# A change to a kernel

A Trainium2 kernel in raw Bass. Each change is traced through the code before it is run; then its result is given, and at the end why.

## The inputs

From the reference program:

~~~python
kernel_name = 'mk_flamingo_gated_d1_seqx_r8_32e749'
~~~

The reference program's inputs, by name, type and shape:

~~~text
x: float32 [16, 256, 128]
ctx_1024: float32 [16, 64, 128]
mask_1x1xSxS2_ik0: int32 [1, 1, 256, 64]
g_xattn: float32 [1]
g_ffn: float32 [1]
L0_xattn_wq: float32 [128, 128]
L0_xattn_bq: float32 [128]
L0_xattn_wk: float32 [128, 128]
L0_xattn_bk: float32 [128]
L0_xattn_wv: float32 [128, 128]
L0_xattn_bv: float32 [128]
L0_xattn_wo: float32 [128, 128]
L0_xattn_bo: float32 [128]
L0_ffn_router_w: float32 [128, 8]
L0_ffn_router_b: float32 [8]
L0_ffn_w1: float32 [8, 128, 1024]
L0_ffn_b1: float32 [8, 1024]
L0_ffn_w2: float32 [8, 512, 128]
L0_ffn_b2: float32 [8, 128]
~~~

## The kernel

This version passes the check below. Parts that the changes do not touch are left out, as marked.

~~~python
from contextlib import ExitStack
import concourse.bass as bass
from concourse import mybir
ALU = mybir.AluOpType
ACT = mybir.ActivationFunctionType
AX = mybir.AxisListType
F32 = mybir.dt.float32
F32R = mybir.dt.float32r
BF16 = mybir.dt.bfloat16
I32 = mybir.dt.int32
P = 128
MASKED = -(2.0 ** 100)
def need(eng, sem, value):
    if isinstance(value, int) and value <= 0:
        return
    eng.wait_ge(sem, value)
def gated_xattn_moe(nc, x, ctx_in, mask, g_xattn, g_ffn, wq, bq, wk, bk, wv, bv, wo, bo,
                    router_w, router_b, w1, b1, w2, b2, out):
    B, S, D = x.shape
    C = ctx_in.shape[1]
    H = 16
    DK = D // H
    E = router_w.shape[1]
    F2 = w1.shape[2]
    F = F2 // 2
    FB = F // P
    TB = S // P
    T = B * TB
    N = B * S
    G = 4
    HG = H // G
    SLOT = P // G
    H2 = H // 2
    PAIRS = H // 2
# ... lines 35 to 37 left out
    CT = T // CH
    FP = B // 2
    ROW = 2 * D + 8
    REGION = N + P
    FT = T + E - 1
    SPARE = FT - T
# ... lines 44 to 59 stand in the diff
            return stack.enter_context(nc.sbuf_tensor("sb_" + name, shape, dt))
        def sem(name):
            return stack.enter_context(nc.semaphore(name))
        ident = sb("ident", [P, P])
        identb = sb("identb", [P, P], BF16)
        before = sb("before", [P, P], BF16)
        ones_b = sb("ones_b", [P, P], BF16)
# ... lines 67 to 73 stand in the diff
        region0 = sb("region0", [P, E])
        region_int = sb("region_int", [P, E], I32)
        region_first = sb("region_first", [P, E])
        minus_half = sb("minus_half", [P, CT])
        pad_rows = sb("pad_rows", [P, ROW])
        w_q = sb("w_q", [P, D])
# ... lines 80 to 82 left out
        w_o = sb("w_o", [P, D])
        w_r = sb("w_r", [P, E])
        b_q = sb("b_q", [P, 1])
        b_k = sb("b_k", [P, 1])
        b_v = sb("b_v", [P, 1])
        b_vb = sb("b_vb", [P, P])
        b_o = sb("b_o", [P, D])
        bo_g = sb("bo_g", [P, D])
        b_r = sb("b_r", [P, E])
        gates = sb("gates", [P, 2])
# ... lines 93 to 95 left out
        b2_g = sb("b2_g", [P, E, D])
        b1_in_rows = sb("b1_in_rows", [E * F2 // P, P])
        b1T = sb("b1T", [P, E, F2 // P])
        xr = sb("xr", [P, T, ROW])
        ctx_sb = sb("ctx_sb", [P, B // 2, D])
        early = sb("early", [P, 4096])
        k4 = sb("k4", [P, B, HG, C])
        k8 = sb("k8", [P, B, H2, C], BF16)
        v_st = sb("v_st", [P, B, G, 64])
# ... lines 105 to 113 stand in the diff
        nmr1 = sb("nmr1", [P, T])
        neg1 = sb("neg1", [P, CT])
        ve1 = sb("ve1", [P, CT])
# ... lines 117 to 124 stand in the diff
        hold = sb("hold", [1, 1])
        st2 = sb("st2", [P, TB, 6])
# ... lines 127 to 148 left out
        r_sum = sb("r_sum", [1, FT])
        tile_expert = sb("tile_expert", [1, FT], I32)
# ... lines 151 to 157 stand in the diff
        fr = early[:, 2048:2048 + NR * ROW].rearrange("p (k r) -> p k r", k=NR)
        pT_flat = pT[:, :, :, :].rearrange("p q a s -> p q (a s)")
        pT_all = pT[:, :, :, :].rearrange("p q a s -> p (q a s)")
        kT = pT_all[:, 0:B * C].rearrange("p (b c) -> p b c", c=C)
        tile_i = pT_all[0:1, 1536:1536 + FT * E].bitcast(I32).rearrange("p (t e) -> p t e", e=E)
        steps_i = oT[0:1, 0:E * T].bitcast(I32).rearrange("p (e t) -> p e t", t=T)
# ... lines 164 to 170 stand in the diff
        fxT = h2T[:, :, 0:P]
        sig, hid = pT_flat[:, 0:2, :], pT_flat[:, 2:4, :]
# ... lines 173 to 175 left out
        psA = bank("A", 2)
        psB = [bank(f"B{g}") for g in range(G)]
# ... lines 178 to 197 stand in the diff
        a_psum, a_max, shift_hi, shift_ready, shift_psum, sm_ready = (
            sem(n) for n in ("a_psum", "a_max", "shift_hi", "shift_ready", "shift_psum", "sm_ready"))
        b_psum, p_ready, pv_done, inv_ready, o_ready = (
            sem(n) for n in ("b_psum", "p_ready", "pv_done", "inv_ready", "o_ready"))
        wo_psum, xb_ready, x2_ready, st2_done, mv2_ready, rstd2_ready, h_ready = (
            sem(n) for n in ("wo_psum", "xb_ready", "x2_ready", "st2_done", "mv2_ready", "rstd2_ready", "h_ready"))
        sigmoid_set = sem("sigmoid_set")
        t2_psum, t2_evac, lg_psum, lg_ready = (sem(n) for n in ("t2_psum", "t2_evac", "lg_psum", "lg_ready"))
        route_dve, onehot_ready, rank_psum, rank_read, region_ready, pos_ready, scattered = (
            sem(n) for n in ("route_dve", "onehot_ready", "rank_psum", "rank_read", "region_ready", "pos_ready", "scattered"))
        table_dve, table_ready, pad_ready, padded = (
# ... lines 209 to 220 left out
        FIRST, LAST = -2, B + 3
# ... lines 222 to 225 left out
        def has(b):
            return 0 <= b < B
        block = stack.enter_context(nc.Block())
        @block.sync
        def _(sp):
            sp.dma_start(ctx_sb[:, :, :], ctx_in.rearrange("(a b) k d -> (b k) a d", b=2)).then_inc(ctx_sem, 16)
            sp.dma_start(w_k[:, :], wk).then_inc(wk_sem, 16)
            xv = x.rearrange("b (t p) d -> p (b t) d", p=P)
            for c in range(CH):
# ... lines 235 to 240 stand in the diff
                             w1.rearrange("e d f -> d e f")[:, i * n:(i + 1) * n, :]).then_inc(w_big, 16)
                sp.dma_start(w_2[:, i * n:(i + 1) * n, :, :],
                             w2.rearrange("e (k p) d -> p e k d", p=P)[:, i * n:(i + 1) * n, :, :])\
                    .then_inc(w_big, 16)
            sp.wait_ge(const_pool, CONSTANTS)
# ... lines 246 to 256 stand in the diff
            def fetch(u, k):
                need(sp, stored[k], 16 * u)
                r = sp.value_load(tile_row[0:1, bass.ds(NR * u + k, 1)], min_val=0, max_val=ROWS - P)
                sp.dma_start(fr[:, k, :], routed[bass.ds(r, P), :]).then_inc(row_in[k], 16)
# ... lines 261 to 263 left out
        def _(pool):
# ... lines 265 to 286 left out
            def rstd(c):
                t0, t1 = c * CT, (c + 1) * CT
                pool.wait_ge(stats_done, 2 * CT * (c + 1))
                need(pool, rstd_ready, 2 * c)
                pool.tensor_scalar(neg1[:, :], mv1[:, t0:t1, 0], -1.0, None, ALU.mult).then_inc(rstd_step, 1)
                pool.tensor_scalar(ve1[:, :], mv1[:, t0:t1, 1], EPS, None, ALU.add).then_inc(rstd_step, 1)
                pool.wait_ge(rstd_step, 2 * c + 2)
# ... lines 294 to 314 stand in the diff
                b = t // TB
                pool.wait_ge(pos_ready, routed_by[b] + 1)
                pool.wait_ge(h_ready, t + 1)
                pool.wait_ge(const_pool, CONSTANTS)
                pool.indirect_dma_start(
                    routed[:, :], bass.IndirectOffsetOnAxis(ap=pos[:, t:t + 1], axis=0),
                    xr[:, t, :], None, bounds_check=ROWS - 1, oob_is_err=True).then_inc(scattered, 16)
            def rstd_2(b):
                par = b % 2
                pool.wait_ge(mv2_ready, TB * (b + 1))
                need(pool, h_ready, TB * (b - 1))
                need(pool, rstd2_ready, 2 * b)
                pool.tensor_scalar(neg2[:, :], mv2[:, par, :, 0], -1.0, None, ALU.mult).then_inc(rstd2_step, 1)
                pool.tensor_scalar(ve2[:, :], mv2[:, par, :, 1], EPS, None, ALU.add).then_inc(rstd2_step, 1)
                pool.wait_ge(rstd2_step, 2 * b + 2)
                pool.tensor_tensor(rstd2[:, par, :], ve2[:, :], minus_half[:, 0:TB], ALU.pow).then_inc(rstd2_ready, 1)
# ... lines 331 to 349 stand in the diff
                    pool.tensor_scalar(b2_g[:, :, :].rearrange("p e d -> p (e d)"),
                                       b2_g[:, :, :].rearrange("p e d -> p (e d)"), tanh_g[:, 1:2], None, ALU.mult)\
                        .then_inc(b2_ready, 1)
            while sent < T:
                scatter(sent)
                sent += 1
# ... lines 356 to 378 left out
        def _(act):
            act.dma_start(mask_i[:, :, :], mask.rearrange("a b (t p) c -> p (a b t) c", p=P)).then_inc(mask_sem, 16)
# ... lines 381 to 395 stand in the diff
                for half in range(2):
                    r0 = C * half
                    act.activation(v_st[r0:r0 + C, 4 * c:4 * c + 4, :, 16:48]
                                   .rearrange("p b g (k h d) -> p (b g) k h d", h=2, d=DK)[:, :, :, half, :],
                                   psB[c][r0:r0 + C, :].rearrange("p (n k h d) -> p n k h d", k=2, h=2, d=DK)
                                   [:, :, :, half, :], ACT.Copy).then_inc(v_ready, 1)
            def normalize(j):
                act.wait_ge(rstd_ready, 2 * (j // 2) + 2)
                need(act, t_psum, j - 1)
                for k in range(1, 4, 2):
                    t = 4 * j + k
                    act.activation(xh[:, j % 2, k, :], xr[:, t, 0:D], ACT.Identity, bias=nmr1[:, t:t + 1],
                                   scale=rstd1[:, t:t + 1]).then_inc(xh_act, 1)
            def turn_out(j):
                act.wait_ge(t_psum, j + 1)
# ... lines 411 to 429 stand in the diff
                    keys8(j + 1)
                if j >= 2 and j < 6:
                    values_in(j - 2)
# ... lines 433 to 439 stand in the diff
                for g in range(G):
                    act.wait_ge(b_psum, G * i + g + 1)
                    act.activation(pT[:, g, :, :].rearrange("p a s -> p (a s)"), psB[g][:, :], ACT.Exp, scale=SCALE)\
                        .then_inc(p_ready, 1)
            def norm2(b):
                par = b % 2
                act.wait_ge(rstd2_ready, 2 * b + 2)
                for k in range(TB):
                    t = TB * b + k
                    act.activation(xr[:, t, D:2 * D], xr[:, t, 0:D], ACT.Identity, bias=nmr2[:, par, k:k + 1],
                                   scale=rstd2[:, par, k:k + 1]).then_inc(h_ready, 1)
            def logits_out(b):
                act.wait_ge(lg_psum, b + 1)
                act.activation(lg_raw[:, TB * b:TB * (b + 1), :].rearrange("p t e -> p (t e)"), psB[0][:, 0:TB * E], ACT.Copy)\
                    .then_inc(lg_ready, 1)
            def turn2_out(b):
                act.wait_ge(t2_psum, b + 1)
                need(act, lg_psum, b - 1)
                act.activation(h2T[:, b % 2, :], psB[1][:, 0:S], ACT.Copy).then_inc(t2_evac, 1)
# ... lines 459 to 484 stand in the diff
                need(act, a_psum2, t - 1)
                act.activation(fxT[:, k, :], psB[2 + k][:, 0:P], ACT.Copy).then_inc(fx_ready, 1)
            def gates_of(t):
# ... lines 488 to 490 left out
                for f in range(FB):
                    act.activation(sig[:, k, f * P:(f + 1) * P], gate_bank(k)[:, f * P:(f + 1) * P], ACT.Sigmoid,
                                   bias=b1T[:, bass.ds(e, 1), FB + f:FB + f + 1].rearrange("p o f -> p (o f)"))\
# ... lines 494 to 502 left out
        def _(dve):
# ... lines 504 to 506 left out
            for k in range(2):
                for half in range(2):
                    c0 = 32 - 16 * k + DK * half
                    dve.memset(v_one[C * half:C * half + C, c0:c0 + DK], 1.0).then_inc(v_zero, 1)
            dve.wait_ge(const_pool, IDENT)
            dve.tensor_copy(identb[:, :], ident[:, :]).then_inc(const_dve, 1)
            dve.tensor_reduce(head_of_row[:, :], ident[:, :].rearrange("p (h d) -> p h d", d=DK), AX.X, ALU.add)\
                .then_inc(const_dve, 1)
            dve.wait_ge(const_dve, 2)
            dve.tensor_reduce(head4[:, :], head_of_row[:, :].rearrange("p (g h) -> p h g", h=HG), AX.X, ALU.add)\
# ... lines 517 to 535 stand in the diff
                for k in range(CT):
                    dve.bn_stats(stats[:, k, :], xr[:, c * CT + k, 0:D]).then_inc(stats_done, 1)
                dve.wait_ge(stats_done, 2 * CT * c + CT)
# ... lines 539 to 597 stand in the diff
            queries(7)
            dve.wait_ge(const_pool, CONSTANTS)
            dve.tensor_copy(rev_expert[:, :], rev_int[:, :]).then_inc(const_dve, 1)
            dve.tensor_copy(region0[:, :], region_int[:, :]).then_inc(const_dve, 1)
# ... lines 602 to 608 stand in the diff
                dve.reciprocal(inv[:, :], psO[:, S:2 * S]).then_inc(inv_ready, 1)
                dve.wait_ge(inv_ready, b + 1)
                need(dve, wo_psum, b)
                dve.tensor_tensor(oT[:, :], psO[:, 0:S], inv[:, :], ALU.mult).then_inc(o_ready, 1)
# ... lines 613 to 623 left out
            def statistics2(b):
                dve.wait_ge(x2_ready, b + 1)
                for k in range(TB):
                    dve.bn_stats(st2[:, k, :], xr[:, TB * b + k, 0:D]).then_inc(st2_done, 1)
            def moments2(b):
                dve.wait_ge(st2_done, TB * (b + 1))
                need(dve, rstd2_ready, 2 * (b - 1))
                for k in range(TB):
                    dve.bn_aggr(mv2[:, b % 2, k, :], st2[:, k, :]).then_inc(mv2_ready, 1)
# ... lines 633 to 643 stand in the diff
                t0, t1 = b0 * TB, b_end * TB
                nt = t1 - t0
                r = 7 * n
                dve.wait_ge(lg_ready, b_end)
                dve.tensor_tensor(lg[:, 0:nt, :], lg_raw[:, t0:t1, :], b_r[:, None, :].to_broadcast([P, nt, E]), ALU.add)\
                    .then_inc(route_dve, 1)
                dve.wait_ge(route_dve, r + 1)
                dve.tensor_reduce(lmax[:, 0:nt], lg[:, 0:nt, :], AX.X, ALU.max).then_inc(route_dve, 1)
# ... lines 652 to 662 left out
            def place(n):
# ... lines 664 to 676 left out
                with nc.allow_low_precision(reason="row numbers: integers below 2**24"):
                    dve.tensor_reduce(pos[:, t0:t1], slot1[:, 0:nt, :], AX.X, ALU.add).then_inc(pos_ready, 1)
            for i in range(FIRST, LAST + 2):
                if has(i - 1):
                    invert(i - 1)
                if has(i + 1):
                    maximum(i + 1, 0)
# ... lines 684 to 696 stand in the diff
                for n, (b0, b_end) in enumerate(GROUPS):
                    if choose_at[n] == i:
                        choose(n)
            dve.wait_ge(region_ready, len(GROUPS))
# ... lines 701 to 754 left out
        def _(pe):
            pe.wait_ge(const_pool, IDENT)
            pe.wait_ge(ctx_sem, 16)
            for c in range(2):
                for k in range(4):
                    last = pe.transpose((psO, psY)[c][:, k * P:(k + 1) * P], ctx_sb[:, 4 * c + k, :], ident[:, :])
# ... lines 761 to 783 stand in the diff
                last.then_inc(t_psum, 1)
            def project(j):
                pe.wait_ge(t_evac, j + 1)
                need(pe, q_ready, j - 1)
                pe.matmul(psA[:, (j % 2) * 512:(j % 2 + 1) * 512], w_q[:, :], turned[:, j % 2, :], start=True, stop=True)\
                    .then_inc(q_psum, 1)
            def project_values(c):
# ... lines 791 to 797 stand in the diff
            pe.wait_ge(k_evac, 1)
            for j in range(FP):
                turn_in(j)
                if j >= 1:
                    project(j - 1)
                if 1 <= j < 5:
                    project_values(j - 1)
                if j == 5:
                    pe.wait_ge(w_in, W_IN)
                    pe.wait_ge(v_ready, 2)
                    pe.wait_ge(bv_ready, 1)
                    pe.transpose(psB[0][:, 0:E * F2 // P], b1_in_rows[:, :], ident[0:E * F2 // P, 0:E * F2 // P])
                    pe.matmul(psB[0][:, P:2 * P], b_vb[:, :], w_o[:, :], start=True, stop=True).then_inc(bo_psum, 1)
            project(FP - 1)
            def maxima(b, t):
                need(pe, a_max, TB * b + t)
                pe.wait_ge(qm_ready, b // 2 + 1)
                for hf in range(2):
                    r = slice(C * hf, C * hf + C)
                    pe.matmul(psA[:, hf * 512:(hf + 1) * 512], qm[r, b, t * P:(t + 1) * P],
                              k8[r, b, :, :].rearrange("p h k -> p (h k)"), start=True, stop=False,
                              tile_position=(C * hf, 0))
                for hf in range(2):
                    r = slice(C * hf, C * hf + C)
                    last = pe.matmul(psA[:, hf * 512:(hf + 1) * 512], maskT[r, t * P:(t + 1) * P],
                                     identb[r, None, C * hf:C * hf + C].to_broadcast([C, H2, C]), start=False, stop=True,
                                     tile_position=(C * hf, 0))
                last.then_inc(a_psum, 1)
            def scores(b):
# ... lines 827 to 834 left out
                for k in range(2):
                    for g in (3, 0, 2, 1):
                        r = slice(SLOT * g, SLOT * g + SLOT)
                        pe.matmul(psB[g][:, k * S:(k + 1) * S], k4[r, b, 2 * k:2 * k + 2, :].rearrange("p h k -> p (h k)"),
# ... lines 839 to 850 stand in the diff
                for k in range(2):
                    for g in range(G):
                        c0 = 32 - 32 * k
                        kept = (v_st[:, b, g, c0:c0 + 32], v_one[:, c0:c0 + 32])[c]
                        last = pe.matmul(psO[SLOT * g:SLOT * g + SLOT, c * S:(c + 1) * S], kept, pT[:, g, k, :],
                                         start=(k == 0), stop=(k == 1), tile_position=(0, SLOT * g))
                return last
            def output(b):
                pe.wait_ge(o_ready, b + 1)
                need(pe, sm_ready, min(b + 2, B))
                for t in range(TB):
                    last = pe.matmul(psY[:, t * D:(t + 1) * D], oT[:, t * P:(t + 1) * P], w_o[:, :], start=True, stop=True)
# ... lines 863 to 875 stand in the diff
                last.then_inc(lg_psum, 1)
            def ranks(n):
                b0, b_end = GROUPS[n]
                t0, t1 = b0 * TB, b_end * TB
# ... lines 880 to 886 stand in the diff
                    w = nt - k
                    last = pe.matmul(psB[2][:, (k + 1) * E:(nt + 1) * E], ones_b[:, :],
                                     onehot[:, t0 + k:t0 + k + 1, :].to_broadcast([P, w, E]), start=False, stop=(k == nt - 1),
                                     skip_group_check=True)
                last.then_inc(rank_psum, 1)
            def shifts(b):
# ... lines 893 to 915 stand in the diff
                    if place_at[n] == i:
# ... lines 917 to 930 stand in the diff
            pe.wait_ge(table_ready, 2)
            pe.wait_ge(w_big, W_BIG)
            def turn(t):
# ... lines 934 to 936 left out
                pe.transpose(psB[2 + k][:, 0:P], fr[:, j, D:2 * D], ident[:, :]).then_inc(fx_psum, 1)
            def up(t):
# ... lines 939 to 942 left out
                for c, done in ((1, g_psum), (0, a_psum2)):
                    for f in range(FB):
                        o = c * F + f * P
                        last = pe.matmul((up_bank, gate_bank)[c](k)[:, f * P:(f + 1) * P], w_1s[:, k, o:o + P], fxT[:, k, :], start=True, stop=True)
                    last.then_inc(done, 1)
            def down(t):
# ... lines 949 to 951 left out
                for f in range(FB):
                    pe.wait_ge(hid_ready, FB * t + f + 1)
                    last = pe.matmul((psO, psY)[k][:, 0:D], hid[:, k, f * P:(f + 1) * P],
# ... lines 955 to 984 left out
~~~

## The check

Each version is built for the chip and then run in the instruction-level simulator with its race detector on. The run must end, and the outputs must be finite and agree with the reference within bounds. A version can fail by a data race, a semaphore race, a deadlock, NaN or inf, wrong values, a read of memory that it has not written, or a refusal by the build. The simulator fills memory that was never written with NaN and refuses most reads of bytes that still belong to an earlier tile.

## Change 1, to the kernel above

~~~diff
--- before.py
+++ after.py
@@ -44,16 +44,17 @@
     ROWS = E * REGION + SPARE * P
     NO_TOKEN = 2 * N
     GT = 4 * TB
-    GROUPS = [(0, 3), (3, 6), (6, 9), (9, 11), (11, 12), (12, 13), (13, 15), (15, 16)]
+    GROUPS = [(0, 3), (3, 6), (6, 9), (9, 11), (11, 12), (12, 14), (14, 15), (15, 16)]
     routed_by = {}
     for n, (b0, b1_) in enumerate(GROUPS):
         for b in range(b0, b1_):
             routed_by[b] = n
-    LATE = B - 2
+    LATE = B - 3
     logits_at = {b: b + (3 if b < LATE else 2) for b in range(B)}
     choose_at = [logits_at[b_end - 1] for b0, b_end in GROUPS]
     place_at = [n + 1 for n in choose_at]
     routed = nc.dram_tensor("routed_rows", (ROWS, ROW), F32, kind="Internal").ap()
+    pad_block = routed[E * REGION:E * REGION + P, :].rearrange("(a b) r -> a (b r)", a=16)
     out_rows = out.rearrange("b s d -> (b s) d")
     with ExitStack() as stack:
         def sb(name, shape, dt=F32):
@@ -67,7 +68,10 @@
         head_of_row = sb("head_of_row", [P, H])
         head4 = sb("head4", [P, HG])
         head8 = sb("head8", [P, H2])
-        head_cols = sb("head_cols", [C + 32, PAIRS, P], BF16)
+        of_slot = sb("of_slot", [P, SLOT])
+        of_head = sb("of_head", [P, HG])
+        shift_cols = sb("shift_cols", [P, 2, P], BF16)
+        key_cols = sb("key_cols", [P, P], BF16)
         v_one = sb("v_one", [P, 2 * 32])
         rev_expert = sb("rev_expert", [P, E])
         rev_int = sb("rev_int", [P, E], I32)
@@ -105,9 +109,6 @@
         mask_i = sb("mask_i", [P, TB, C], I32)
         mask_b = sb("mask_b", [P, TB, 2, C], BF16)
         maskT = sb("maskT", [P, S], BF16)
-        seen = sb("seen", [P, TB, C])
-        some = sb("some", [P, TB])
-        some_b = sb("some_b", [P, TB], BF16)
         stats = sb("stats", [P, CT, 6])
         mv1 = sb("mv1", [P, T, 2])
         rstd1 = sb("rstd1", [P, T])
@@ -117,8 +118,8 @@
         qT = sb("qT", [P, B, S])
         qm = sb("qm", [P, B, S], BF16)
         top = sb("top", [P, 2, TB, H])
-        shift = sb("shift", [P, TB, 2, H], BF16)
-        sm = sb("sm", [C + 32, 2, S], BF16)
+        shift = sb("shift", [P, TB, P], BF16)
+        sm = sb("sm", [P, 2, S], BF16)
         pT = sb("pT", [P, G, 2, S])
         inv = sb("inv", [P, S])
         oT = sb("oT", [P, S])
@@ -151,7 +152,7 @@
         tile_row = sb("tile_row", [1, FT], I32)
         pad_i = sb("pad_i", [1, E], I32)
         NR = 6
-        ctxT = early[:, 0:2048].rearrange("p (b a c) -> p b a c", b=B, a=2)
+        ctxT = early[:, 0:2048].rearrange("p (b r c) -> p b r c", b=B, r=2)
         xh = early[:, 2048:3072].rearrange("p (j t d) -> p j t d", j=2, d=D)
         turned = early[:, 3072:4096].rearrange("p (j s) -> p j s", j=2)
         w_1s = early[:, 0:2 * F2].rearrange("p (k f) -> p k f", k=2)
@@ -164,7 +165,6 @@
         ctx_flat = ctx_sb[:, :, :].rearrange("p a d -> p (a d)")
         steps_f = ctx_flat[0:1, 0:E * T].rearrange("p (e t) -> p e t", t=T)
         tile_f = ctx_flat[0:1, 256:256 + FT * E].rearrange("p (t e) -> p t e", e=E)
-        q_keep = inv[:, :]
         over = early[0:1, 0:E * T].rearrange("p (e t) -> p e t", t=T)
         past = early[0:1, 256:256 + FT * E].rearrange("p (t e) -> p t e", e=E)
         jumps = early[0:1, 768:768 + FT * E].rearrange("p (t e) -> p t e", e=E)
@@ -178,20 +178,22 @@
         psO = bank("O")
         psY = bank("Y")
         psO16 = psO[:, :].bitcast(BF16)
+        shift_parts = shift[:, :, :].rearrange("p t (g x) -> p t g x", g=G)
+        tops = top[:, :, :, :].rearrange("p a t (g h) -> p a t g h", g=G)
         psY16 = psY[:, :].bitcast(BF16)
         ctx_sem, mask_sem, wk_sem, wv_sem, wqk_sem, w_in, w_big = (
             sem(n) for n in ("ctx_sem", "mask_sem", "wk_sem", "wv_sem", "wqk_sem", "w_in", "w_big"))
         x_in = [sem(f"x_in{c}") for c in range(CH)]
         const_pool, const_dve = sem("const_pool"), sem("const_dve")
         pads_in = sem("pads_in")
-        ctx_psum, ctx_evac, mask_dve, mask_psum, mask_evac = (
-            sem(n) for n in ("ctx_psum", "ctx_evac", "mask_dve", "mask_psum", "mask_evac"))
+        ctx_psum, ctx_evac, ctx_evac1, shift_zero, mask_dve, mask_psum, mask_evac = (
+            sem(n) for n in ("ctx_psum", "ctx_evac", "ctx_evac1", "shift_zero", "mask_dve", "mask_psum", "mask_evac"))
         k_psum, k_evac, k4_ready, k8_ready = (
             sem(n) for n in ("k_psum", "k_evac", "k4_ready", "k8_ready"))
         v_psum, v_ready, v_zero, wv_swapped = sem("v_psum"), sem("v_ready"), sem("v_zero"), sem("wv_swapped")
         tanh_done, bv_ready, bo_psum, bo_sum, bo_ready, b1_turned, b1_ready, b2_ready = (
             sem(n) for n in ("tanh_done", "bv_ready", "bo_psum", "bo_sum", "bo_ready", "b1_turned", "b1_ready", "b2_ready"))
-        stats_done, rstd_ready, xh_pool, xh_act = (sem(n) for n in ("stats_done", "rstd_ready", "xh_pool", "xh_act"))
+        stats_done, rstd_ready, xh_dve, xh_act = (sem(n) for n in ("stats_done", "rstd_ready", "xh_dve", "xh_act"))
         rstd_step, rstd2_step = sem("rstd_step"), sem("rstd2_step")
         t_psum, t_evac, q_psum, q_ready, qm_ready = (
             sem(n) for n in ("t_psum", "t_evac", "q_psum", "q_ready", "qm_ready"))
@@ -235,6 +237,15 @@
                 sp.dma_start(xr[:, c * CT:(c + 1) * CT, 0:D], xv[:, c * CT:(c + 1) * CT, :]).then_inc(x_in[c], 16)
                 if c == 0:
                     sp.dma_start(w_v[:, :], wv).then_inc(wv_sem, 16)
+            sp.dma_start(gates[:, 0:1], g_xattn.rearrange("(o n) -> o n", o=1).to_broadcast([P, 1])).then_inc(w_in, 16)
+            sp.dma_start(gates[:, 1:2], g_ffn.rearrange("(o n) -> o n", o=1).to_broadcast([P, 1])).then_inc(w_in, 16)
+            sp.dma_start(b_v[:, :], bv.rearrange("(d o) -> d o", o=1)).then_inc(w_in, 16)
+            sp.dma_start(b_o[:, :], bo.rearrange("(o n) -> o n", o=1).to_broadcast([P, D])).then_inc(w_in, 16)
+            sp.dma_start(w_o[:, :], wo).then_inc(w_in, 16)
+            sp.dma_start(w_r[:, :], router_w).then_inc(w_in, 16)
+            sp.dma_start(b_r[:, :], router_b.rearrange("(o n) -> o n", o=1).to_broadcast([P, E])).then_inc(w_in, 16)
+            sp.dma_start(b1_in_rows[:, :], b1.rearrange("e (k p) -> (e k) p", p=P)).then_inc(w_in, 16)
+            sp.dma_start(b2_g[:, :, :], b2.rearrange("(o e) d -> o e d", o=1).to_broadcast([P, E, D])).then_inc(w_big, 16)
             for i in range(W_PARTS):
                 n = E // W_PARTS
                 sp.dma_start(w_1[:, i * n:(i + 1) * n, :],
@@ -246,11 +257,11 @@
             for k in range(SPARE):
                 r0 = E * REGION + k * P
                 sp.dma_start(routed[r0:r0 + P, :], pad_rows[:, :]).then_inc(pads_in, 16)
+            sp.wait_ge(pads_in, 16 * SPARE)
             sp.wait_ge(pad_ready, 1)
             for e in range(E // 2):
                 r = sp.value_load(pad_i[0:1, e:e + 1], min_val=0, max_val=ROWS - P)
-                sp.dma_start(routed[bass.ds(r, P), :], pad_rows[:, :]).then_inc(padded, 16)
-            sp.wait_ge(pads_in, 16 * SPARE)
+                sp.dma_start(routed[bass.ds(r, P), :].rearrange("(a b) r -> a (b r)", a=16), pad_block).then_inc(padded, 16)
             sp.wait_ge(scattered, 16 * T)
             sp.wait_ge(padded, 16 * E)
             sp.wait_ge(table_ready, 2)
@@ -294,21 +305,11 @@
                 pool.tensor_tensor(rstd1[:, t0:t1], ve1[:, :], minus_half[:, :], ALU.pow).then_inc(rstd_ready, 1)
                 pool.wait_ge(rstd_ready, 2 * c + 1)
                 pool.tensor_tensor(nmr1[:, t0:t1], neg1[:, :], rstd1[:, t0:t1], ALU.mult).then_inc(rstd_ready, 1)
-            def normalize(j):
-                need(pool, t_psum, j - 1)
-                for k in range(0, 4, 2):
-                    t = 4 * j + k
-                    pool.tensor_scalar(xh[:, j % 2, k, :], xr[:, t, 0:D], mv1[:, t, 0:1], rstd1[:, t:t + 1],
-                                       ALU.subtract, ALU.mult).then_inc(xh_pool, 1)
             for c in range(CH):
                 rstd(c)
-                normalize(2 * c)
-                normalize(2 * c + 1)
             def add_bias(b):
                 pool.wait_ge(bo_ready, 1)
                 need(pool, t_psum, b // 2 + 1)
-                need(pool, xh_act, 2 * (b // 2 + 1))
-                pool.wait_ge(xh_pool, 2 * (b // 2 + 1))
                 pool.tensor_tensor(xr[:, b * TB:(b + 1) * TB, 0:D], xr[:, b * TB:(b + 1) * TB, 0:D],
                                    bo_g[:, None, :].to_broadcast([P, TB, D]), ALU.add).then_inc(xb_ready, 1)
             def scatter(t):
@@ -331,19 +332,20 @@
                 pool.wait_ge(rstd2_ready, 2 * b + 1)
                 pool.tensor_tensor(nmr2[:, par, :], neg2[:, :], rstd2[:, par, :], ALU.mult).then_inc(rstd2_ready, 1)
             ready, sent = 0, 0
-            for i in range(FIRST, LAST):
-                if has(i):
-                    add_bias(i)
-                room = 3 if i <= B else 2
-                while sent < ready and room:
-                    scatter(sent)
-                    sent += 1
-                    room -= 1
+            add_bias(0)
+            for i in range(1, LAST):
                 if has(i - 1):
                     rstd_2(i - 1)
                 for n, (b0, b_end) in enumerate(GROUPS):
                     if place_at[n] == i:
                         ready = b_end * TB
+                room = 3 if i < B else T
+                while sent < ready and room:
+                    scatter(sent)
+                    sent += 1
+                    room -= 1
+                if has(i):
+                    add_bias(i)
                 if i == 2:
                     pool.wait_ge(w_big, W_BIG)
                     pool.wait_ge(tanh_done, 1)
@@ -381,15 +383,6 @@
             act.dma_start(b_k[:, :], bk.rearrange("(d o) -> d o", o=1)).then_inc(wk_sem, 16)
             act.dma_start(w_q[:, :], wq).then_inc(wqk_sem, 16)
             act.dma_start(b_q[:, :], bq.rearrange("(d o) -> d o", o=1)).then_inc(wqk_sem, 16)
-            act.dma_start(gates[:, 0:1], g_xattn.rearrange("(o n) -> o n", o=1).to_broadcast([P, 1])).then_inc(w_in, 16)
-            act.dma_start(gates[:, 1:2], g_ffn.rearrange("(o n) -> o n", o=1).to_broadcast([P, 1])).then_inc(w_in, 16)
-            act.dma_start(b_v[:, :], bv.rearrange("(d o) -> d o", o=1)).then_inc(w_in, 16)
-            act.dma_start(b_o[:, :], bo.rearrange("(o n) -> o n", o=1).to_broadcast([P, D])).then_inc(w_in, 16)
-            act.dma_start(w_o[:, :], wo).then_inc(w_in, 16)
-            act.dma_start(w_r[:, :], router_w).then_inc(w_in, 16)
-            act.dma_start(b_r[:, :], router_b.rearrange("(o n) -> o n", o=1).to_broadcast([P, E])).then_inc(w_in, 16)
-            act.dma_start(b1_in_rows[:, :], b1.rearrange("e (k p) -> (e k) p", p=P)).then_inc(w_in, 16)
-            act.dma_start(b2_g[:, :, :], b2.rearrange("(o e) d -> o e d", o=1).to_broadcast([P, E, D])).then_inc(w_big, 16)
             def values_in(c):
                 act.wait_ge(v_psum, c + 1)
                 act.wait_ge(v_zero, 6)
@@ -411,19 +404,28 @@
                 need(act, q_psum, j - 1)
                 act.activation(turned[:, j % 2, :], (psO, psY)[j % 2][:, :], ACT.Copy).then_inc(t_evac, 1)
             def queries(j):
-                act.wait_ge(q_ready, j + 1)
-                act.activation(qm[:, 2 * j:2 * j + 2, :], qT[:, 2 * j:2 * j + 2, :], ACT.Copy).then_inc(qm_ready, 1)
+                act.wait_ge(q_psum, j + 1)
+                act.activation(qT[:, 2 * j:2 * j + 2, :].rearrange("p b s -> p (b s)"),
+                               psA[:, (j % 2) * 512:(j % 2 + 1) * 512], ACT.Identity, bias=b_q[:, 0:1]).then_inc(q_ready, 1)
             def keys8(h):
                 act.wait_ge(k_evac, 1)
                 act.wait_ge(const_dve, 4)
                 act.activation(k8[:, :, h, :], kT[:, :, :], ACT.Copy, scale=head8[:, h:h + 1]).then_inc(k8_ready, 1)
+            act.wait_ge(ctx_psum, 2)
+            act.activation(ctxT[:, 8:16, :, :],
+                           psY[:, :].rearrange("p (b c) -> p b c", b=8)[:, :, None, :].to_broadcast([P, 8, 2, C]), ACT.Copy).then_inc(ctx_evac1, 1)
+            act.wait_ge(wk_sem, 32)
+            act.wait_ge(k_psum, 1)
+            act.activation(kT[:, :, :].rearrange("p b c -> p (b c)"), psA[:, :], ACT.Identity, bias=b_k[:, 0:1])\
+                .then_inc(k_evac, 1)
+            act.wait_ge(wqk_sem, 32)
             keys8(0)
             normalize(0)
             normalize(1)
             for j in range(FP):
                 turn_out(j)
-                if j >= 2:
-                    queries(j - 2)
+                if j >= 1:
+                    queries(j - 1)
                 if j + 2 < FP:
                     normalize(j + 2)
                 if j < 3:
@@ -433,7 +435,6 @@
                 if j == 4:
                     act.wait_ge(w_in, W_IN)
                     act.activation(tanh_g[:, :], gates[:, :], ACT.Tanh).then_inc(tanh_done, 1)
-            queries(FP - 2)
             queries(FP - 1)
             def exps(i):
                 need(act, pv_done, i)
@@ -459,26 +460,27 @@
             def shifts(b):
                 act.wait_ge(shift_psum, b + 1)
                 need(act, b_psum, G * (b - 1))
-                act.activation(sm[C:C + 32, b % 2, :], psY16[0:32, 0:S], ACT.Copy).then_inc(sm_ready, 1)
-            act.wait_ge(mask_evac, 3)
+                act.activation(sm[:, b % 2, :], psY16[:, 0:S], ACT.Copy).then_inc(sm_ready, 1)
             for i in range(FIRST, LAST):
                 if has(i):
                     exps(i)
                 if has(i - 3) and logits_at[i - 3] == i:
                     logits_out(i - 3)
                 if has(i - 2):
-                    norm2(i - 2)
                     turn2_out(i - 2)
                 if has(i - 2) and logits_at[i - 2] == i:
                     logits_out(i - 2)
+                if has(i - 1):
+                    norm2(i - 1)
                 if has(i + 1):
                     shifts(i + 1)
                 if i == B - 1:
                     act.activation(hold[:, :], tanh_g[0:1, 0:1], ACT.Sigmoid).then_inc(sigmoid_set, 1)
+            act.wait_ge(pads_in, 16 * SPARE)
             act.wait_ge(pad_ready, 1)
             for e in range(E // 2, E):
                 r = act.value_load(pad_i[0:1, e:e + 1], min_val=0, max_val=ROWS - P)
-                act.dma_start(routed[bass.ds(r, P), :], pad_rows[:, :]).then_inc(padded, 16)
+                act.dma_start(routed[bass.ds(r, P), :].rearrange("(a b) r -> a (b r)", a=16), pad_block).then_inc(padded, 16)
             def rows(t):
                 k = t % 2
                 act.wait_ge(fx_psum, t + 1)
@@ -517,19 +519,21 @@
                 .then_inc(const_dve, 1)
             dve.tensor_reduce(head8[:, :], head_of_row[:, :].rearrange("p (s h) -> p h s", h=H2), AX.X, ALU.add)\
                 .then_inc(const_dve, 1)
-            for c in range(2):
-                dve.wait_ge(ctx_psum, c + 1)
-                dve.tensor_copy(ctxT[:, 8 * c:8 * c + 8, :, :],
-                                (psO, psY)[c][:, :].rearrange("p (b k) -> p b k", k=C)[:, :, None, :]
-                                .to_broadcast([P, 8, 2, C])).then_inc(ctx_evac, 1)
+            dve.tensor_reduce(of_slot[:, :], ident[:, :].rearrange("p (g x) -> p x g", g=G), AX.X, ALU.add).then_inc(const_dve, 1)
+            dve.wait_ge(ctx_psum, 1)
+            dve.tensor_copy(ctxT[:, 0:8, :, :],
+                            psO[:, :].rearrange("p (b c) -> p b c", b=8)[:, :, None, :].to_broadcast([P, 8, 2, C])).then_inc(ctx_evac, 1)
+            dve.tensor_tensor(key_cols[:, :].rearrange("p (a c) -> p a c", c=C), ident[:, None, 0:C].to_broadcast([P, 2, C]),
+                              ident[:, None, C:P].to_broadcast([P, 2, C]), ALU.add).then_inc(const_dve, 1)
+            dve.wait_ge(const_dve, 5)
+            dve.tensor_tensor(of_head[:, :], of_slot[:, 0:HG], of_slot[:, HG:2 * HG], ALU.add).then_inc(const_dve, 1)
             dve.wait_ge(mask_sem, 16)
             dve.tensor_scalar(mask_b[:, :, :, :], mask_i[:, :, None, :].to_broadcast([P, TB, 2, C]), 0.0, MASKED,
                               ALU.is_equal, ALU.mult).then_inc(mask_dve, 1)
-            dve.tensor_scalar(seen[:, :, :], mask_i[:, :, :], 0.0, None, ALU.not_equal).then_inc(mask_dve, 1)
-            dve.wait_ge(mask_dve, 2)
-            dve.tensor_reduce(some[:, :], seen[:, :, :], AX.X, ALU.max).then_inc(mask_dve, 1)
-            dve.wait_ge(mask_dve, 3)
-            dve.tensor_copy(some_b[:, :], some[:, :]).then_inc(mask_dve, 1)
+            dve.memset(shift[:, :, :], 0.0).then_inc(shift_zero, 1)
+            dve.wait_ge(const_dve, 7)
+            dve.tensor_copy(shift_cols[:, :, :].rearrange("p k (a c) -> p (k a) c", c=C),
+                            of_head[:, :, None].to_broadcast([P, HG, C])).then_inc(const_dve, 1)
             def statistics(c):
                 dve.wait_ge(x_in[c], 16)
                 need(dve, stats_done, 2 * CT * c)
@@ -539,59 +543,60 @@
                 for k in range(CT):
                     dve.bn_aggr(mv1[:, c * CT + k, :], stats[:, k, :]).then_inc(stats_done, 1)
             def queries(j):
-                dve.wait_ge(q_psum, j + 1)
-                dve.scalar_tensor_tensor(out=qT[:, 2 * j:2 * j + 2, :],
-                                         in0=psA[:, (j % 2) * 512:(j % 2 + 1) * 512].rearrange("p (b s) -> p b s", s=S),
-                                         scalar=b_q[:, 0:1], in1=q_keep[:, None, :].to_broadcast([P, 2, S]),
-                                         op0=ALU.add, op1=ALU.mult).then_inc(q_ready, 1)
+                dve.wait_ge(q_ready, j + 1)
+                dve.tensor_copy(qm[:, 2 * j:2 * j + 2, :], qT[:, 2 * j:2 * j + 2, :]).then_inc(qm_ready, 1)
+            def normalize(j):
+                dve.wait_ge(rstd_ready, 2 * (j // 2) + 1)
+                need(dve, t_psum, j - 1)
+                for k in range(0, 4, 2):
+                    t = 4 * j + k
+                    dve.tensor_scalar(xh[:, j % 2, k, :], xr[:, t, 0:D], mv1[:, t, 0:1], rstd1[:, t:t + 1],
+                                      ALU.subtract, ALU.mult).then_inc(xh_dve, 1)
+            def keys4(h):
+                dve.tensor_scalar(k4[:, :, h, :], kT[:, :, :], head4[:, h:h + 1], None, ALU.mult).then_inc(k4_ready, 1)
+            def keys8(h):
+                dve.tensor_scalar(k8[:, :, h, :], kT[:, :, :], head8[:, h:h + 1], None, ALU.mult).then_inc(k8_ready, 1)
             statistics(0)
-            dve.wait_ge(wk_sem, 32)
-            dve.wait_ge(k_psum, 1)
-            dve.tensor_scalar(kT[:, :, :].rearrange("p b k -> p (b k)"), psA[:, :], b_k[:, 0:1], None, ALU.add)\
-                .then_inc(k_evac, 1)
-            dve.wait_ge(mask_psum, 1)
-            dve.tensor_copy(maskT[:, :], psO16[:, 0:S]).then_inc(mask_evac, 1)
-            for par in range(2):
-                dve.tensor_copy(sm[0:C, par, :], psO16[0:C, 0:S]).then_inc(mask_evac, 1)
-            dve.tensor_copy(q_keep[:, :], psO[:, S:2 * S]).then_inc(mask_evac, 1)
-            statistics(1)
             dve.wait_ge(wv_sem, 16)
             for k in range(2):
                 dve.tensor_copy(w_vp[:, :].rearrange("p (g k r) -> p g k r", k=2, r=16)[:, :, k, :],
                                 w_v[:, :].rearrange("p (g k r) -> p g k r", k=2, r=16)[:, :, 1 - k, :])\
                     .then_inc(wv_swapped, 1)
-            dve.wait_ge(wqk_sem, 32)
-            dve.wait_ge(mask_evac, 4)
+            dve.wait_ge(mask_psum, 1)
+            dve.tensor_copy(maskT[:, :], psO16[:, 0:S]).then_inc(mask_evac, 1)
+            statistics(1)
             dve.wait_ge(k_evac, 1)
-            for h in range(2):
-                dve.tensor_scalar(k4[:, :, h, :], kT[:, :, :], head4[:, h:h + 1], None, ALU.mult).then_inc(k4_ready, 1)
+            keys4(0)
+            normalize(0)
+            keys4(1)
+            normalize(1)
+            statistics(2)
             queries(0)
-            statistics(2)
+            normalize(2)
+            keys4(2)
             queries(1)
-            for h in range(2, HG):
-                dve.tensor_scalar(k4[:, :, h, :], kT[:, :, :], head4[:, h:h + 1], None, ALU.mult).then_inc(k4_ready, 1)
+            normalize(3)
+            statistics(3)
             queries(2)
-            statistics(3)
+            normalize(4)
+            keys4(3)
+            keys8(4)
+            queries(3)
+            normalize(5)
+            keys8(5)
+            keys8(6)
+            queries(4)
+            normalize(6)
+            keys8(7)
+            queries(5)
+            normalize(7)
             dve.wait_ge(w_in, W_IN)
             dve.tensor_copy(b_vb[:, :], b_v[:, 0:1].to_broadcast([P, P])).then_inc(bv_ready, 1)
-            queries(3)
-            for h in range(4, 6):
-                dve.tensor_scalar(k8[:, :, h, :], kT[:, :, :], head8[:, h:h + 1], None, ALU.mult).then_inc(k8_ready, 1)
-            queries(4)
-            for h in range(6, H2):
-                dve.tensor_scalar(k8[:, :, h, :], kT[:, :, :], head8[:, h:h + 1], None, ALU.mult).then_inc(k8_ready, 1)
-            queries(5)
-            dve.tensor_copy(head_cols[0:C, :, :].rearrange("p q (a c) -> p (q a) c", c=C),
-                            ident[0:C, None, 0:C].to_broadcast([C, H, C])).then_inc(const_dve, 1)
-            dve.tensor_tensor(head_cols[C:C + 32, :, :].rearrange("p q (a c) -> p (q a) c", c=C),
-                              ident[C:C + 32, C:C + H, None].to_broadcast([32, H, C]),
-                              ident[C:C + 32, C + H:C + 2 * H, None].to_broadcast([32, H, C]), ALU.add)\
-                .then_inc(const_dve, 1)
+            queries(6)
             dve.wait_ge(bo_psum, 1)
             dve.tensor_tensor(bo_g[:, :], psB[0][:, P:2 * P], b_o[:, :], ALU.add).then_inc(bo_sum, 1)
             dve.tensor_copy(b1T[:, :, :].rearrange("p e k -> p (e k)"), psB[0][:, 0:E * F2 // P])\
                 .then_inc(b1_ready, 1)
-            queries(6)
             dve.wait_ge(bo_sum, 1)
             dve.wait_ge(tanh_done, 1)
             dve.tensor_scalar(bo_g[:, :], bo_g[:, :], tanh_g[:, 0:1], None, ALU.mult).then_inc(bo_ready, 1)
@@ -602,7 +607,7 @@
             dve.tensor_copy(region_first[:, :], region_int[:, :]).then_inc(const_dve, 1)
             dve.tensor_copy(steps_f[:, :, :], steps_i[:, :, :]).then_inc(const_dve, 1)
             dve.tensor_copy(tile_f[:, :, :], tile_i[:, :, :]).then_inc(const_dve, 1)
-            dve.wait_ge(const_dve, 11)
+            dve.wait_ge(const_dve, 13)
             def invert(b):
                 dve.wait_ge(pv_done, b + 1)
                 need(dve, o_ready, b)
@@ -633,11 +638,14 @@
             def shift_high(b):
                 dve.wait_ge(a_max, TB * (b + 1))
                 need(dve, shift_psum, b)
-                dve.tensor_scalar(shift[:, :, 0, :], top[:, b % 2, :, :], -1.0, None, ALU.mult).then_inc(shift_hi, 1)
+                if b == 0:
+                    dve.wait_ge(shift_zero, 1)
+                dve.tensor_scalar(shift_parts[:, :, :, 0:HG], tops[:, b % 2, :, :, :], -1.0, None, ALU.mult)\
+                    .then_inc(shift_hi, 1)
             def shift_low(b):
                 dve.wait_ge(shift_hi, b + 1)
-                dve.scalar_tensor_tensor(out=shift[:, :, 1, :], in0=top[:, b % 2, :, :], scalar=-1.0,
-                                         in1=shift[:, :, 0, :], op0=ALU.mult, op1=ALU.subtract)\
+                dve.scalar_tensor_tensor(out=shift_parts[:, :, :, HG:2 * HG], in0=tops[:, b % 2, :, :, :], scalar=-1.0,
+                                         in1=shift_parts[:, :, :, 0:HG], op0=ALU.mult, op1=ALU.subtract)\
                     .then_inc(shift_ready, 1)
             def choose(n):
                 b0, b_end = GROUPS[n]
@@ -684,13 +692,12 @@
                 if has(i - 1):
                     add_residual(i - 1)
                     statistics2(i - 1)
+                    moments2(i - 1)
                 for n, (b0, b_end) in enumerate(GROUPS):
                     if place_at[n] == i:
                         place(n)
                 if has(i + 1):
                     maximum(i + 1, 1)
-                if has(i - 1):
-                    moments2(i - 1)
                 if has(i + 1):
                     shift_high(i + 1)
                     shift_low(i + 1)
@@ -761,23 +768,21 @@
                 last.then_inc(ctx_psum, 1)
             pe.wait_ge(wk_sem, 32)
             for c in range(2):
-                pe.wait_ge(ctx_evac, c + 1)
+                pe.wait_ge((ctx_evac, ctx_evac1)[c], 1)
                 last = pe.matmul(psA[:, c * 512:(c + 1) * 512], w_k[:, :], ctxT[:, 8 * c:8 * c + 8, 0, :],
                                  start=True, stop=True)
             last.then_inc(k_psum, 1)
-            pe.wait_ge(mask_dve, 4)
+            pe.wait_ge(mask_dve, 1)
             pe.wait_ge(const_dve, 1)
             for t in range(TB):
-                pe.transpose(psO16[:, t * P:(t + 1) * P], mask_b[:, t, :, :].rearrange("p a k -> p (a k)"), identb[:, :])
-            for t in range(TB):
-                last = pe.matmul(psO[:, S + t * P:S + (t + 1) * P], some_b[:, t:t + 1].to_broadcast([P, P]), identb[:, :],
-                                 start=True, stop=True)
+                last = pe.transpose(psO16[:, t * P:(t + 1) * P], mask_b[:, t, :, :].rearrange("p a k -> p (a k)"),
+                                    identb[:, :])
             last.then_inc(mask_psum, 1)
             def turn_in(j):
                 if j == 0:
-                    pe.wait_ge(mask_evac, 4)
+                    pe.wait_ge(mask_evac, 1)
                 need(pe, t_evac, j - 1)
-                pe.wait_ge(xh_pool, 2 * (j + 1))
+                pe.wait_ge(xh_dve, 2 * (j + 1))
                 pe.wait_ge(xh_act, 2 * (j + 1))
                 for k in range(4):
                     last = pe.transpose((psO, psY)[j % 2][:, k * P:(k + 1) * P], xh[:, j % 2, k, :], ident[:, :])
@@ -791,7 +796,7 @@
                 if c == 0:
                     pe.wait_ge(wv_swapped, 2)
                 for k in range(4):
-                    last = pe.matmul(psB[c][:, k * D:(k + 1) * D], ctxT[:, 4 * c + k, :, :].rearrange("p a k -> p (a k)"),
+                    last = pe.matmul(psB[c][:, k * D:(k + 1) * D], ctxT[:, 4 * c + k, :, :].rearrange("p r c -> p (r c)"),
                                      w_vp[:, :], start=True, stop=True)
                 last.then_inc(v_psum, 1)
             pe.wait_ge(wqk_sem, 32)
@@ -839,12 +844,20 @@
                                   qT[r, b, :], start=(k == 0), stop=False, tile_position=(SLOT * g, 0),
                                   skip_group_check=True)
             def masks(b):
+                for k in range(2):
+                    for g in range(G):
+                        r = slice(C * (g % 2), C * (g % 2) + C)
+                        pe.matmul(psB[g][:, k * S:(k + 1) * S], key_cols[r, :], maskT[r, :], start=False, stop=False,
+                                  tile_position=(C * (g % 2), 0), skip_group_check=True)
+            def subtract_maxima(b):
                 pe.wait_ge(sm_ready, b + 1)
-                for g in range(G):
-                    for k in range(2):
-                        last = pe.matmul(psB[g][:, k * S:(k + 1) * S], head_cols[:, 2 * g + k, :], sm[:, b % 2, :],
-                                         start=False, stop=(k == 1), skip_group_check=True)
-                    last.then_inc(b_psum, 1)
+                for k in range(2):
+                    for g in range(G):
+                        r = slice(SLOT * g, SLOT * g + SLOT)
+                        last = pe.matmul(psB[g][:, k * S:(k + 1) * S], shift_cols[r, k, :], sm[r, b % 2, :], start=False,
+                                         stop=(k == 1), tile_position=(SLOT * g, 0), skip_group_check=True)
+                        if k == 1:
+                            last.then_inc(b_psum, 1)
             def values(b, c):
                 pe.wait_ge(p_ready, G * (b + 1))
                 need(pe, o_ready, b)
@@ -863,13 +876,13 @@
                 last.then_inc(wo_psum, 1)
             def turn2(b):
                 pe.wait_ge(h_ready, TB * (b + 1))
-                need(pe, p_ready, min(G * (b + 3), G * B))
+                need(pe, p_ready, min(G * (b + 2) + 2, G * B))
                 for k in range(TB):
                     last = pe.transpose(psB[1][:, k * P:(k + 1) * P], xr[:, TB * b + k, D:2 * D], ident[:, :])
                 last.then_inc(t2_psum, 1)
             def logits(b):
                 pe.wait_ge(t2_evac, b + 1)
-                need(pe, p_ready, min(G * (b + 4), G * B))
+                need(pe, p_ready, min(G * (b + 3) + 1, G * B))
                 for k in range(TB):
                     last = pe.matmul(psB[0][:, k * E:(k + 1) * E], h2T[:, b % 2, k * P:(k + 1) * P], w_r[:, :],
                                      start=True, stop=True)
@@ -880,7 +893,7 @@
                 nt = t1 - t0
                 pe.wait_ge(onehot_ready, n + 1)
                 need(pe, region_ready, n)
-                need(pe, p_ready, min(G * (place_at[n] + 1), G * B))
+                need(pe, p_ready, min(G * place_at[n] + 3, G * B))
                 pe.matmul(psB[2][:, 0:nt * E], before[:, :], onehot[:, t0:t1, :], start=True, stop=False,
                           skip_group_check=True)
                 for k in range(nt):
@@ -893,23 +906,24 @@
                 pe.wait_ge(shift_ready, b + 1)
                 need(pe, x2_ready, b - 1)
                 for t in range(TB):
-                    last = pe.transpose(psY16[0:32, t * P:(t + 1) * P], shift[:, t, :, :].rearrange("p a h -> p (a h)"),
-                                        identb[:, :])
+                    last = pe.transpose(psY16[:, t * P:(t + 1) * P], shift[:, t, :], identb[:, :])
                 last.then_inc(shift_psum, 1)
-            pe.wait_ge(mask_evac, 4)
+            pe.wait_ge(mask_evac, 1)
             pe.wait_ge(k4_ready, HG)
             pe.wait_ge(k8_ready, H2)
-            pe.wait_ge(const_dve, 11)
+            pe.wait_ge(const_dve, 13)
             pe.wait_ge(const_pool, CONSTANTS)
             pe.wait_ge(q_ready, FP)
             pe.wait_ge(t_evac, FP)
             for i in range(FIRST, LAST + 2):
                 if has(i):
-                    masks(i)
+                    subtract_maxima(i)
                 if has(i - 1):
                     output(i - 1)
                 if has(i - 3) and logits_at[i - 3] == i:
                     logits(i - 3)
+                if has(i - 2):
+                    turn2(i - 2)
                 if has(i + 1):
                     maxima(i + 1, 1)
                 for n, (b0, b_end) in enumerate(GROUPS):
@@ -917,14 +931,12 @@
                         ranks(n)
                 if has(i):
                     values(i, 1)
-                if has(i - 2):
-                    turn2(i - 2)
-                if has(i):
                     values(i, 0).then_inc(pv_done, 1)
                 if has(i - 2) and logits_at[i - 2] == i:
                     logits(i - 2)
                 if has(i + 1):
                     scores(i + 1)
+                    masks(i + 1)
                     shifts(i + 1)
                 if has(i + 2):
                     maxima(i + 2, 0)
~~~

### Trace

1. Hunks in order.
- GROUPS (12,14),(14,15); LATE = B-3; DRAM view `pad_block`.
- `head_cols` replaced by `of_slot`, `of_head`, `shift_cols`, `key_cols`.
- `seen`, `some`, `some_b`, `q_keep` removed; `shift` [P,TB,P], `sm` [P,2,S].
- Views `shift_parts`, `tops`; semaphores `ctx_evac1`, `shift_zero`, `xh_dve`.
- Weight DMAs move from act to sp; pads are copied from `pad_block` after `pads_in`.
- Pool loses `normalize` and two waits in `add_bias`; its loop is reordered.
- Act takes the qT, kT and psY-to-ctxT evacuations; `norm2(i-1)`; the wait `mask_evac 3` goes.
- Dve gets new constants, `normalize`, qm copy, `const_dve` 13, split shift, earlier `moments2`.
- Pe: `masks` and `subtract_maxima`, lower `p_ready` thresholds, `turn2` earlier.

2. Shapes. GROUPS end at 16, so B=16, FP=8. `psO[:, S:2*S]` in a 512 bank gives S=256, TB=2, T=32. D=128, DK=8, C=64, G=4, HG=4, SLOT=32. `stats_done` 2*CT with j//2 gives CT=8, CH=4. LAST=19.

3. `const_dve`. New order: identb 1, head_of_row 2, head4 3, head8 4, of_slot 5, key_cols 6, of_head 7, shift_cols 8, then five copies to 13. The old count was 4+2+5=11, matching the old constant. `dve.wait_ge(const_dve, 5)` covers of_slot before of_head, and 7 covers of_head before shift_cols. Act's `const_dve 4` still means head8. `keys4` reads head4 after dve's own wait of 7.

4. Early PSUM. Does the mask transpose overwrite psO before ctxT is taken? Pe waits `ctx_evac` 1 before the K matmul, which comes earlier. `turn_in(1)` writes psY after the `ctx_evac1` wait. `turn_in(0)` waits `mask_evac` 1, now the only increment. Act reads psA as kT after `k_psum` 1; pe waits `k_evac` 1 before `project(0)`. `project(j)` needs `q_ready` j-1, now raised by act's read of that half. Act `keys8` waits `k_evac` 1 on its own write, dve waits it before `keys4(0)`.

5. Prologue cycle? Act: turn_out(j), queries(j-1), normalize(j+2). Pe: turn_in(j), project(j-1). Dve: normalize(j+1) precedes queries(j-1), normalize(2) follows statistics(2) and queries(0). queries(0) needs act j=1, needing turn_in(1) and project(0), needing only normalize(0,1). normalize(4) needs rstd(2) from statistics(2); normalize(6) follows statistics(3). Pe at j=5 waits `bv_ready`, raised after dve normalize(7) and queries(5). Dve queries(5) needs `q_ready` 6, raised by act queries(5) at j=6, which needs `q_psum` 6, that is project(5), issued by pe at j=6.

6. Following that chain with numbers. Pe loop j=5: turn_in(5), project(4), then `pe.wait_ge(bv_ready, 1)`. At this point `q_psum` is 5 and `t_psum` is 6. project(5) stands at j=6, behind that wait. Act at j=6 runs `turn_out(6)` with `act.wait_ge(t_psum, 7)`, which needs turn_in(6), also behind it; so `q_ready` stays at 5 (queries(0..4)). Dve order is `keys8(7)`, `queries(5)`, `normalize(7)`, `dve.wait_ge(w_in, W_IN)`, `tensor_copy(b_vb...)...then_inc(bv_ready, 1)`. `queries(5)` runs `dve.wait_ge(q_ready, 6)` and stands in front of the only printed increment of `bv_ready`. In the old code the copy stood before queries(3), so the order was free. Is the `if j == 5` block unchanged? It is printed in the kernel body and no hunk touches it; the pe hunk near it alters only `project_values`. Is there another raiser of `bv_ready`? The diff keeps the single copy as a context line and adds none; an earlier raise in the omitted lines would have left the old wait meaningless for `b_vb`, and none is printed. The cycle: pe waits `bv_ready` 1, dve waits `q_ready` 6, act waits `t_psum` 7, which only pe raises.

7. Checking FP and indices once more, since the finding rests on them. `for j in range(FP)` with FP = B//2 = 8 agrees with `queries(7)` on dve. Act `queries(j - 1)` for j>=1: j=5 gives queries(4), `q_ready` 5. Pe `project(j - 1)`: j=5 gives project(4), `q_psum` 5, enough for act queries(4). Dve queries(4) passes on 5; normalize(6) needs `t_psum` 5 and `rstd_ready` 7, both reachable; queries(5) needs 6 and blocks on every schedule.

8. Accesses before the block: could a race come first? Dve `normalize(j)` waits `rstd_ready` 2c+1, which covers rstd1; mv1 is covered through pool's `stats_done` wait. xh reuse is held by `t_psum` j-1. Pool `add_bias(0)` waits `bo_ready`, never raised, so it does not run. Its dropped waits would be covered by `t_psum` b//2+1, since turn_in waits both `xh_dve` and `xh_act`. Pool `rstd(c)` back to back: `need(pool, rstd_ready, 2*c)` protects neg1 and ve1. `project_values(c)` reads ctxT after both evacuation waits. `turned` reuse has `q_psum` j-1. Dve's copy of qT into qm follows `q_ready`.

9. Legality of new operands. `key_cols` add: both inputs are `ident` from partition 0, one quadrant. Act Copy reads psY with a stride-0 broadcast and writes fp32 SBUF. kT activation reads 1024 fp32 across psA's two banks, as the old dve op did, within the 4K PSUM free size on the Trainium skill page "ScalarE: Activation LUTs". `shift_cols[r, k, :]` and `sm[r]` start at 32g, matching `tile_position`; `key_cols[r]` and `maskT[r]` at 0 or 64, matching theirs. Each row tile g writes its own bank psB[g]. `shift_parts` operands have four dims. The bf16 transpose into psY16 is [128,128] with even runs. SBUF: head_cols (2 KiB), seen freed; about 1.2 KiB added, net smaller.

10. DMAs. `w_in` keeps eight increments and `w_big` its b2 one. `pad_block` is rows E*REGION onward, written by the spare copy k=0; sp and act both wait `pads_in` 16*SPARE before reading. The copies behind these waits on `pad_ready` lie past the block.

11. Main loop, briefly. `turn2(b)` at i=b+2 writes psB[1] after `p_ready` 4(b+2)+2, that is exps(i) g=1; `logits` writes psB[0] after g=0; `ranks` psB[2] after g=2. `norm2(i-1)` raises `h_ready` a trip before turn2 needs it. The waits in `scores` that guard these banks are left out, so that reuse cannot be settled; none of it is reached.

12. Weighing. The first fault is the wait cycle in steps 6 and 7, certain on every schedule, with no race or refused operand found ahead of it. The forecast is a deadlock in the prologue at pe's `bv_ready` wait.

Verdict before the run: it deadlocks (chance of passing: 3 in 100).

### Result

The version deadlocked.

~~~text
DeadlockException: Deadlock detected!
simulate(): machine quiescent with 12 timeline(s) still parked — deadlock:
  Core 0: DVE waits for ACT, ACT waits for PE, PE waits for DVE.
  Core 0: DVE is stuck at I-4300 (TensorCopy, kernel.py:547): q_ready (Sem146) is 5 and must be >= 6. ACT I-2090 (Activation, kernel.py:408) would add 1, but comes 2 instructions after I-2087, where ACT is stuck; 2 more instructions would add to it.
  Core 0: ACT is stuck at I-2087 (EventSemaphore, just before kernel.py:405): t_psum (Sem143) is 6 and must be >= 7. PE I-7494 (Matmult, kernel.py:788) would add 1, but comes 6 instructions after I-7486, where PE is stuck; 1 more instruction would add to it.
  Core 0: PE is stuck at I-7486 (Matmult, kernel.py:814): bv_ready (Sem130) is 0 and must be >= 1. DVE I-4306 (TensorCopy, kernel.py:594) would add 1, but comes 4 instructions after I-4300, where DVE is stuck.
  Core 0: SP is stuck at I-87 (TensorLoad, kernel.py:263): pad_ready (Sem180) is 0 and must be >= 1. DVE I-4880 (TensorCopy, kernel.py:713) would add 1, but comes 356 instructions after I-4300, where DVE is stuck.
  Core 0: PL is stuck at I-778 (EventSemaphore, just before kernel.py:313): bo_ready (Sem133) is 0 and must be >= 1. DVE I-4314 (TensorScalarPtr, kernel.py:602) would add 1, but comes 9 instructions after I-4300, where DVE is stuck.
~~~

## Trying a fix

Step 6 found this cycle: DVE at `queries(5)` (`q_ready` 5, needs 6), ACT at `turn_out(6)` (`t_psum` 6, needs 7), PE at `bv_ready` 0. The `b_vb` copy can be moved ahead of `queries(5)`; PL and SP only wait behind DVE.

~~~diff
--- before.py
+++ after.py
@@ -589,8 +589,8 @@
             normalize(6)
             keys8(7)
+            dve.wait_ge(w_in, W_IN)
+            dve.tensor_copy(b_vb[:, :], b_v[:, 0:1].to_broadcast([P, P])).then_inc(bv_ready, 1)
             queries(5)
             normalize(7)
-            dve.wait_ge(w_in, W_IN)
-            dve.tensor_copy(b_vb[:, :], b_v[:, 0:1].to_broadcast([P, P])).then_inc(bv_ready, 1)
             queries(6)
             dve.wait_ge(bo_psum, 1)
~~~

The copy now needs only `w_in`, whose DMAs wait for no engine, so PE can leave `j == 5`, run `turn_in(6)` and `project(5)`, and let ACT raise `q_ready` to 6. `normalize(6)` already stands earlier. No count or space changes. The main loop has not run yet: its reordered `turn2`, `masks` and `norm2` trace through without a cycle, but waits in left-out lines of `scores` and a possible hidden race leave real doubt. Chance of passing: 75 in 100.

The patched version passed the check.

The run confirms the cure: the prologue ends and the main loop agrees with the reference in the simulator; the patched version was not run on a chip. It leaves the rest of the change standing and gives up only the order in which `queries(5)` and `normalize(7)` ran before the `w_in` wait. Directly after `queries(4)` the two lines would also stand clear of the cycle.

## Why change 1 failed

The rule comes from the code: on an in-order queue, a wait must not stand ahead of the work that its raiser depends on. Before the change, the last query ahead of the `b_vb` copy was `queries(2)`, which needed only `project(2)`, issued at j=3. A chip would hang too (not run): the Trainium skill page "Debugging Trainium Hangs" lists unsatisfiable semaphore waits as a cause.

The trace in hindsight. Step 6 decided it, and step 7 recounted it correctly.

One clause of step 5 is false: on DVE `normalize(j+1)` does not precede `queries(j-1)` but follows it and precedes `queries(j)`, as the printed order `queries(0)`, `normalize(2)`, `queries(1)` shows. The verdict did not rest on that clause.

One sentence of step 9 is too wide: that each row tile g writes its own bank `psB[g]` holds for `subtract_maxima` but not for `masks`, whose row tiles start at 0 and 64 and each write two banks. So `psB[1]`, `psB[2]` and `psB[3]` take score and mask matmuls from different row tiles, with only queue order between `scores(i + 1)` and `masks(i + 1)` in the printed lines. The Trainium skill page "PSUM — Partial Sum Buffer" leaves it to software to keep different row tiles off one bank at the same time, and the pass in the simulator does not settle this for a chip.

Step 2 inferred CT=8 and CH=4 with CH's definition left out. Step 6 rested on no other raiser of `bv_ready` in left-out lines; the message names I-4306 as the one to come. Step 10's `w_in` and `w_big` counts (`W_IN` and `W_BIG` are not printed) and step 11's bank reuse rested on left-out lines. The patched version keeps those lines and passed the check, which clears them in the simulator only. The run showed no second fault.

To carry over. When hand-scheduled work is moved between engines or reordered on a queue, take each wait whose raiser moved or now stands behind other waits (here the one under `if j == 5`), and check that every wait ahead of that raiser can be met by work that does not itself depend, directly or through another engine, on the first wait being passed.
